# A change to a kernel

A Trainium2 kernel in raw Bass for eight cores. Each change is traced through the code before it is run; then its result is given, and at the end why.

## The inputs

From the reference program:

~~~python
kernel_name = 'mk_cond_resid_d4_seqx_r8_c6db6d'
~~~

The reference program's inputs, by name, type and shape, before any split over the cores:

~~~text
x: float32 [8, 128, 512]
itok_B_1_7: int32 [8]
itok_Bx16_0_63: int32 [8, 16]
itok_B_207_1644: int32 [8]
itok_B_0_2: int32 [8]
pos_BxS: int32 [8, 128]
itok_B_0_7: int32 [8]
mask_BxS_bf1: bool [8, 128]
L0_cond_weight: float32 [512, 512]
L0_cond_bias: float32 [512]
L0_cond_lora_a_weights: float32 [8, 16, 512]
L0_cond_lora_b_weights: float32 [8, 512, 16]
L0_cond_scaling_factors: float32 [8]
L1_cond_Wq: float32 [4096, 512]
L1_cond_Wk: float32 [1024, 512]
L1_cond_Wv: float32 [1024, 512]
L1_cond_Wo: float32 [512, 4096]
L1_cond_q_norm_w: float32 [128]
L1_cond_k_norm_w: float32 [128]
L1_cond_k_cache: float32 [64, 32, 8, 128]
L1_cond_v_cache: float32 [64, 32, 8, 128]
L2_cond_W: float32 [512, 512]
L2_cond_lora_A: float32 [5, 512, 32]
L2_cond_lora_B_w: float32 [512, 32]
L3_cond_wq: float32 [512, 4096]
L3_cond_wk: float32 [512, 1024]
L3_cond_wv: float32 [512, 1024]
L3_cond_wo: float32 [4096, 512]
L3_cond_aq: float32 [8, 512, 16]
L3_cond_bq: float32 [8, 16, 4096]
L3_cond_ak: float32 [8, 512, 16]
L3_cond_bk: float32 [8, 16, 1024]
L3_cond_av: float32 [8, 512, 16]
L3_cond_bv: float32 [8, 16, 1024]
L3_cond_ao: float32 [8, 4096, 16]
L3_cond_bo: float32 [8, 16, 512]
~~~

## The kernel

This version passes the check below. Parts that the changes do not touch are left out, as marked.

~~~python
from contextlib import ExitStack
import numpy as np
import concourse.bass as bass
from concourse import mybir
F32 = mybir.dt.float32
F32R = mybir.dt.float32r
I32 = mybir.dt.int32
U8 = mybir.dt.uint8
ALU = mybir.AluOpType
ACT = mybir.ActivationFunctionType
NCORES = 8
B, S, DM = 8, 128, 512
P = 128
CH = DM // P
HD = 128
HALF = HD // 2
G, HG = 8, 4
QW = HG * HD
KVW = 2 * HD
PW = QW + KVW
PAGES, PSIZE, NPP = 64, 32, 16
CACHE = NPP * PSIZE
CC = CACHE // P
KEYS = CACHE + S
# ... lines 25 to 28 left out
RANK0, RANK2, RANK3 = 16, 32, 16
OW = DM + RANK3
OH = OW // 2
BLOCK = 32
STACK = 3 * BLOCK
# ... lines 34 to 37 left out
FMAX = float(np.finfo(np.float32).max)
LORA_SCALING2 = 16 / 32
# ... lines 40 to 45 left out
W0_AT, WQKV1_AT, W2_AT, WQKV3_AT = 0, 1, 1 + G, 2 + G
IN_SLOTS, OUT_GROUPS = 8, 3
FIRST_SPLIT = WQKV1_AT + 2
ROW_A0, ROW_B0, ROW_A2, ROW_A3, ROW_BO3, ROW_KV = range(6)
N_ROWS = ROW_KV + CC * G // GPG
class Pair:
    def __init__(self, hi, lo):
        self.hi, self.lo = hi, lo
    def __getitem__(self, key):
        return Pair(self.hi[key], self.lo[key])
class AttentionSems:
    def __init__(self, sem, layer):
        self.q_done = sem(layer + "_q_done")
        self.kv_done = sem(layer + "_kv_done")
        self.q_sb = sem(layer + "_q_sb")
# ... lines 61 to 72 left out
        self.norm_done = sem(layer + "_norm_done")
        self.p_t = sem(layer + "_p_t")
        self.p_hi = sem(layer + "_p_hi")
        self.p_lo = sem(layer + "_p_lo")
        self.pv_done = sem(layer + "_pv_done")
        self.o_sb = sem(layer + "_o_sb")
        self.out_done = sem(layer + "_out_done")
class CachedSems(AttentionSems):
    def __init__(self, sem, layer):
# ... lines 82 to 89 left out
        self.vc_lo = sem(layer + "_vc_lo")
        self.summed = sem(layer + "_summed")
        self.scale_done = sem(layer + "_scale_done")
# ... lines 93 to 98 stand in the diff
        self.ao_sb = sem(layer + "_ao_sb")
class DenseSems:
    def __init__(self, sem, layer):
        self.a_in = sem(layer + "_a_in")
        self.a_hi = sem(layer + "_a_hi")
        self.a_split = sem(layer + "_a_split")
        self.b_in = sem(layer + "_b_in")
        self.low_done = sem(layer + "_low_done")
        self.low_sb = sem(layer + "_low_sb")
        self.sum_done = sem(layer + "_sum_done")
        self.x_added = sem(layer + "_x_added")
def build(nc, d, out):
    with ExitStack() as ctx:
        def sb(name, shape, dt=F32):
            return ctx.enter_context(nc.sbuf_tensor(name, shape, dt))
# ... lines 114 to 117 left out
        def sem(name):
            return ctx.enter_context(nc.semaphore(name))
        x = sb("x", [P, DM])
        xT = pair("xT", [P, CH, S])
        xT_f = sb("xT_f", [P, CH, S])
        w_in_st = sb("w_in_st", [P, IN_SLOTS, PW])
        w_in = pair("w_in", [P, 2, CH, PW])
        w_out = sb("w_out", [P, OUT_GROUPS, HG, OW])
# ... lines 126 to 132 left out
        probs = sb("probs", [P, HG, KEYS])
        pT = pair("pT", [P, 3, QW])
        qkv = sb("qkv", [P, PW])
# ... lines 136 to 161 left out
        a0 = sb("a0", [P, CH * RANK0])
        a2_st = sb("a2_st", [P, CH * RANK2])
        a2 = pair("a2", [P, CH * RANK2])
        a3_st = sb("a3_st", [P, CH * 3 * RANK3])
        a3 = pair("a3", [P, CH, 2 * BLOCK])
# ... lines 167 to 172 stand in the diff
        b3_st, b3_hi, b3_lo = (kv_st[:].rearrange("p t c w -> p (t c w)")[:, i * PW:(i + 1) * PW] for i in range(3))
        b3_all = Pair(b3_hi.bitcast(F32R), b3_lo.bitcast(F32R))
        ao_st = sb("ao_st", [P, G, HG * RANK3])
        o_low = sb("o_low", [P, RANK3])
        o_lowT = low[0:RANK3]
        warm = sb("warm", [P, 1])
        neg_half = sb("neg_half", [P, HG + 1])
        tp0, tp1, pq, po = ps("tp0"), ps("tp1"), ps("pq"), ps("po")
        sc = [ps("sc0", 1024), ps("sc1", 1024)]
        kcT_ps, qT_ps, kT_ps1, kT_ps3 = (sc[1][:, 512:1024], sc[1][:, 0:QW], sc[0][:, 512:512 + S],
                                         tp1[:, KVW:KVW + S])
        pkv = tp1[:, 0:KVW]
# ... lines 185 to 191 stand in the diff
            "small_in", "fixed_in", "x_in", "const_in", "attn_in"))
        bias_in, norms_in = sem("bias_in"), sem("norms_in")
        w_in_arrived = [sem(f"w_in_arrived{i}") for i in range(IN_SLOTS)]
        w_out_arrived = [[sem(f"w_out_arrived{i}_{h}") for h in range(HG)] for i in range(OUT_GROUPS)]
        w_in_hi, w_in_split = ([sem(f"{n}{c}") for c in range(CH)] for n in ("w_in_hi", "w_in_split"))
# ... lines 197 to 204 left out
        norms_made, a3_zeroed, a3_hi, a3_split = (sem(n) for n in (
            "norms_made", "a3_zeroed", "a3_hi", "a3_split"))
# ... lines 207 to 212 stand in the diff
        def out_arrived(m, h):
            return w_out_arrived[m % OUT_GROUPS][h], 16 * (m // OUT_GROUPS + 1)
        def in_width(n):
            return DM if n in (W0_AT, W2_AT) else PW
        def in_slot(n, c):
            k = n * CH + c
# ... lines 219 to 225 stand in the diff
                eng.wait_ge(A.kv_done, g + 1)
        def split_count(n):
            return n - FIRST_SPLIT + 1
        def wait_in_free(eng, n):
            if n - 2 >= FIRST_SPLIT:
                wait_multiplied(eng, n - 2)
        def in_hi(eng, copy, n, c):
            slot, arrived = in_slot(n, c)
            wait_in_free(eng, n)
            eng.wait_ge(w_in_arrived[slot], arrived)
            w = in_width(n)
            copy(w_in.hi[:, n % 2, c, 0:w], w_in_st[:, slot, 0:w]).then_inc(w_in_hi[c], 1)
        def in_lo(eng, ops, n, c):
            slot, _ = in_slot(n, c)
            eng.wait_ge(w_in_hi[c], split_count(n))
            w = in_width(n)
            ops.tensor_tensor(w_in.lo[:, n % 2, c, 0:w], w_in_st[:, slot, 0:w],
                              w_in.hi[:, n % 2, c, 0:w].bitcast(F32), ALU.subtract)\
               .then_inc(w_in_split[c], 1)
        def wait_out_free(eng, m, h):
            used = m - OUT_GROUPS
            if used >= 0:
                A, g = (A1, used) if used < G else (A3, used - G)
                eng.wait_ge(A.out_done, HG * g + h + 1)
        def three(outp, left, right, start, stop):
            nc.tensor.matmul(outp, left.hi, right.hi, start=start, stop=False)
            nc.tensor.matmul(outp, left.hi, right.lo, start=False, stop=False)
            return nc.tensor.matmul(outp, left.lo, right.hi, start=False, stop=stop)
        def normalise(ops, first, end):
            p = probs[:, first:end, :]
            r = recip[:, first:end].rearrange("p (h o) -> p h o", o=1).to_broadcast([P, end - first, KEYS])
# ... lines 257 to 262 stand in the diff
        def kv_arrived(g):
            return kv_in[(g // GPG) % 2], 16 * CC * (g // GPG // 2 + 1)
        block = ctx.enter_context(nc.Block())
        @block.sync
        def _(sp):
            def load_in(n):
                src = (d["w0"] if n == W0_AT else d["w2"] if n == W2_AT else
                       d["wqkv1"][n - WQKV1_AT] if n < W2_AT else d["wqkv3"][n - WQKV3_AT])
# ... lines 271 to 273 left out
                for c in range(CH):
                    slot, _ = in_slot(n, c)
                    if used >= FIRST_SPLIT:
                        sp.wait_ge(w_in_split[c], split_count(used))
                    sp.dma_start(w_in_st[:, slot, 0:in_width(n)], src[:, c]).then_inc(w_in_arrived[slot], 16)
            def load_out(m):
                src = d["wo1"][m] if m < G else d["wo3"][m - G]
                for h in range(HG):
                    wait_out_free(sp, m, h)
                    sp.dma_start(w_out[:, m % OUT_GROUPS, h, 0:DM], src[:, h]).then_inc(out_arrived(m, h)[0], 16)
            def place_b3(g):
                if g >= 2:
                    sp.wait_ge(A3.q_done, g - 1)
                    sp.wait_ge(A3.kv_done, g - 1)
                for i, part in enumerate((b3_lo, b3_hi, b3_hi)):
                    for below, lo, hi in ((0, 0, QW + HD), (RANK3, QW + HD, PW)):
                        at = i * BLOCK + below
                        sp.dma_start(b3[at:at + RANK3, g % 2, lo:hi].bitcast(F32),
                                     part[g * RANK3:(g + 1) * RANK3, lo:hi]).then_inc(b3_placed[g % 2], 16)
            sp.dma_start(small[:], d["small"]).then_inc(small_in, 16)
            load_in(W0_AT)
            sp.dma_start(b_dense[RANK0:RANK0 + 1, 0:DM], d["bias"]).then_inc(bias_in, 16)
            sp.dma_start(norm_w[:], d["norms"].to_broadcast([P, 4, HALF])).then_inc(norms_in, 16)
            sp.wait_ge(D0.a_in, 16)
            load_in(WQKV1_AT)
            load_in(WQKV1_AT + 1)
            sp.dma_start(b_dense[0:RANK2, 0:DM], d["b2"]).then_inc(D2.b_in, 16)
            sp.dma_start(attn_u8[:], d["attn"].to_broadcast([P, S])).then_inc(attn_in, 16)
# ... lines 302 to 319 left out
            for half in range(2):
                at = slice(half * DM // 2, (half + 1) * DM // 2)
                sp.wait_ge(x_final, half + 1)
                sp.dma_start(out[:, at], x[:, at]).then_inc(out_stored, 16)
            sp.wait_ge(out_stored, 32)
        @block.tensor
        def _(pe):
            def transposes(outs_ins):
                for o, i in outs_ins:
                    last = nc.tensor.matmul(o, i, ident[:], start=True, stop=True, is_transpose=True)
# ... lines 330 to 345 stand in the diff
                    if flips is not None:
                        pe.wait_ge(t_f, 2 * flips - 1 + c // 2)
                    pe.wait_ge(w_in_arrived[slot], arrived)
                    last = nc.tensor.matmul(bank, xT_f[:, c], w_in_st[:, slot, lo:hi], start=(c == 0),
                                            stop=stop and c == CH - 1)
                    if c == CH - 2 and between is not None:
                        between()
                return last
            def weigh(bank, n, lo, hi, stop, flips=None, between=None):
                for c in range(CH):
                    if flips is not None:
                        pe.wait_ge(t_hi, 2 * (flips - 2) - 1 + c // 2)
                    pe.wait_ge(w_in_split[c], split_count(n))
                    w = w_in[:, n % 2, c, lo:hi]
                    nc.tensor.matmul(bank, xT.hi[:, c], w.hi, start=(c == 0), stop=False)
                    nc.tensor.matmul(bank, xT.hi[:, c], w.lo, start=False, stop=False)
                if flips is not None:
                    pe.wait_ge(t_lo, 2 * (flips - 2))
                if between is not None:
                    between()
                for c in range(CH):
                    last = nc.tensor.matmul(bank, xT.lo[:, c], w_in.hi[:, n % 2, c, lo:hi],
                                            start=False, stop=stop and c == CH - 1)
                return last
            def dense0():
                def low_ranks():
                    pe.wait_ge(D0.a_in, 16)
                    for c in range(CH):
                        last = nc.tensor.matmul(tp1[0:RANK0, 0:S], a0[:, c * RANK0:(c + 1) * RANK0], xT_f[:, c],
                                                start=(c == 0), stop=(c == CH - 1))
                    last.then_inc(D0.low_done, 1)
                weigh_whole(dense_ps, W0_AT, 0, DM, False, 1, low_ranks)
                pe.wait_ge(D0.b_in, 16)
                pe.wait_ge(bias_in, 16)
                pe.wait_ge(half_made, 1)
                pe.wait_ge(D0.low_sb, 1)
                nc.tensor.matmul(dense_ps, low[0:RANK0 + 1], b_dense[0:RANK0 + 1, 0:DM], start=False, stop=True)\
                    .then_inc(D0.sum_done, 1)
                keep_warm(4)
# ... lines 385 to 400 stand in the diff
                def flip_cached(g):
                    pe.wait_ge(*kv_arrived(g))
# ... lines 403 to 420 left out
                def project_q(g):
                    if cached and g >= 2:
                        pe.wait_ge(A.o_sb, g - 1)
# ... lines 424 to 435 left out
                    last.then_inc(A.q_done, 1)
# ... lines 437 to 441 left out
                def flip_q(g):
                    pe.wait_ge(A.roped_done, 2 if cached and g == 0 else 2 * g + 1)
                    transposes([(qT_ps[:, h * P:(h + 1) * P], roped[:, h * HD:(h + 1) * HD])
                                for h in range(HG)]).then_inc(A.qk_t, 1)
                def flip_k(g):
                    pe.wait_ge(A.roped_done, 2 * g + 2)
                    if not cached:
                        pe.wait_ge(A.v_hi, g + 1)
                    transposes([(kT_ps, roped[:, QW:QW + HD])]).then_inc(A.qk_t, 1)
# ... lines 451 to 467 left out
                def project_out(g, heads):
                    banks = ((po[:], 0, DM),) if cached else ((po[:, 0:OH], 0, OH), (po2, OH, OW))
                    m = first_out + g
                    pe.wait_ge(A.o_sb, g + 1)
                    if not cached:
                        pe.wait_ge(A.ao_sb, g + 1)
                    for h in heads:
# ... lines 475 to 486 stand in the diff
                        if cached and g > 0:
                            pe.wait_ge(A.q_sb, min(g + 2, G))
                            pe.wait_ge(A.rope_a, min(g + 3, G + 1))
                        if cached:
                            pe.wait_ge(A.vc_lo, g + 1)
                        pe.wait_ge(A.v_lo, g + 1)
                    pe.wait_ge(A.p_lo, chunks * g + c + 1)
                    three(po[:] if cached and g == 0 else o_ps, v[:, g % 2, c if cached else CC], pT[:, c % 3], c == 0, c == chunks - 1)\
                        .then_inc(A.pv_done, 1)
                def step1(g):
# ... lines 497 to 515 left out
                    pe.wait_ge(A.norm_done, g + 1)
                    flip_p(g, 0)
                    if not last:
                        pe.wait_ge(A.kv_sb, g + 2)
                        pe.wait_ge(A.v_hi, g + 2)
                    flip_p(g, 1)
# ... lines 522 to 532 stand in the diff
                        flip_k(g + 1)
                    times_v(g, 3, NCH)
                    times_v(g, 4, NCH)
                    if last:
                        project_out(g - 1, [3])
                def step3(g):
                    last = g == G - 1
                    pe.wait_ge(A.qk_hi, 2 * g + 2)
# ... lines 541 to 567 stand in the diff
                    project_q(0)
                    keep_warm(16)
                else:
                    project_q(0)
                    project_kv(0)
                    keep_warm(6)
                flip_q(0)
                flip_k(0)
# ... lines 576 to 582 stand in the diff
            flip_x(None)
# ... lines 584 to 590 stand in the diff
            nc.tensor.matmul(tp0[0:RANK3, 0:S], o_low[:], ident[:], start=True, stop=True,
                             is_transpose=True).then_inc(final_t, 1)
            pe.wait_ge(bo_in, 16)
            pe.wait_ge(final_sb, 1)
            for half in range(2):
                at = slice(half * DM // 2, (half + 1) * DM // 2)
                nc.tensor.matmul((tp1, pq)[half][:, 0:DM // 2], o_lowT, b_dense[0:RANK3, at], start=True, stop=True)\
                    .then_inc(final_sum, 1)
        @block.scalar
        def _(act):
            def copy(o, i, **kw):
                return nc.scalar.activation(o, i, ACT.Copy, **kw)
            def flip_whole(n):
                for half in range(2):
                    act.wait_ge(t_done, 2 * n - 1 + half)
                    copy(xT_f[:, 2 * half:2 * half + 2], flipped[half]).then_inc(t_f, 1)
            def flip_hi(n):
                for half in range(2):
                    act.wait_ge(t_done, 2 * n - 1 + half)
                    copy(xT.hi[:, 2 * half:2 * half + 2], flipped[half]).then_inc(t_hi, 1)
            def low_of(D, rank, scale):
                act.wait_ge(D.low_done, 1)
                act.wait_ge(half_made, 1)
                copy(low[0:rank], tp1[0:rank, 0:S], scale=scale).then_inc(D.low_sb, 1)
            def take_kv(A, g):
                if g >= 1:
                    act.wait_ge(A.v_lo, g)
                act.wait_ge(A.kv_done, g + 1)
                copy(qkv[:, QW:PW], pkv).then_inc(A.kv_sb, 1)
                copy(v.hi[:, g % 2, CC, :], pkv[:, HD:KVW]).then_inc(A.v_hi, 1)
# ... lines 621 to 626 stand in the diff
            def values_hi(g):
                act.wait_ge(*kv_arrived(g))
                copy(v.hi[:, g % 2, 0:CC, :], kv_of(g, HD, HD)).then_inc(A1.vc_hi, 1)
            def take_flipped_q(A, g, q):
                act.wait_ge(A.qk_t, 2 * g + 1)
                copy(q, qT_ps).then_inc(A.qk_hi, 1)
            def take_flipped_k(A, g, k, kT_ps):
                act.wait_ge(A.qk_t, 2 * g + 2)
                copy(k, kT_ps).then_inc(A.qk_hi, 1)
            def exp(A, g, h, width):
                act.wait_ge(A.masked, HG * g + h + 1)
                p = probs[:, h, 0:width]
                nc.scalar.activation(p, p, ACT.Exp, bias=neg_max[:, h:h + 1], scale=-1.0,
# ... lines 640 to 646 stand in the diff
                        act.wait_ge(A1.recip_done, 2 * g + h // 2 + 1)
                    copy(probs[:, h, :], probs[:, h, :], scale=recip[:, h:h + 1]).then_inc(A1.scaled, 1)
            def step1(g):
                last = g == G - 1
                between = g > 0 and not last
                if between:
                    in_hi(act, copy, g + 3, 3)
# ... lines 654 to 687 left out
                act.wait_ge(A1.pv_done, NCH * g + NCH)
                copy(o_of(g), po[:] if g == 0 else o_ps1).then_inc(A1.o_sb, 1)
            def split_b3():
                act.wait_ge(b3_in, 16)
                copy(b3_all.hi, b3_st).then_inc(b3_hi_made, 1)
            def step3(g):
                last = g == G - 1
                for h in range(HG):
                    exp(A3, g, h, S)
                if 0 < g < G - 2:
# ... lines 698 to 710 stand in the diff
                if g + 3 < G:
                    in_hi(act, copy, WQKV3_AT + g + 3, 2)
                    in_hi(act, copy, WQKV3_AT + g + 3, 3)
                act.wait_ge(A3.pv_done, g + 1)
                copy(o_of(g), o_ps3).then_inc(A3.o_sb, 1)
            act.dma_start(fixed[:], d["fixed"]).then_inc(fixed_in, 16)
            act.dma_start(x[:], d["x"]).then_inc(x_in, 16)
            act.dma_start(freqs[:], d["freqs"].to_broadcast([P, 2, HALF])).then_inc(const_in, 16)
# ... lines 719 to 723 left out
            act.wait_ge(D0.b_in, 16)
# ... lines 725 to 729 left out
            copy(xT.hi[:], xT_f[:]).then_inc(x1_hi, 1)
            values_hi(0)
            take_q(A1, 0)
            take_flipped_q(A1, 0, qT.hi[:])
            take_flipped_k(A1, 0, kT.hi[:, CACHE:KEYS], kT_ps1)
# ... lines 735 to 744 stand in the diff
            act.wait_ge(low3_done, 1)
            copy(low3_hi_q_kv[:], low3_ps).then_inc(low3_hi, 1)
            act.wait_ge(low3_hi, 1)
            for m in range(2):
# ... lines 749 to 761 stand in the diff
            act.wait_ge(final_t, 1)
            copy(o_lowT, tp0[0:RANK3, 0:S]).then_inc(final_sb, 1)
        @block.vector
        def _(dve):
            vec = nc.vector
            count = [0]
            def link(ins):
                count[0] += 1
                ins.then_inc(dve_step, 1)
                dve.wait_ge(dve_step, count[0])
            def lo_part(dst, src, hi_sem, value, lo_sem):
                dve.wait_ge(hi_sem, value)
                vec.tensor_tensor(dst.lo, src, dst.hi.bitcast(F32), ALU.subtract).then_inc(lo_sem, 1)
            def flip_lo(n):
                for half in range(2):
                    lo_part(xT[:, 2 * half:2 * half + 2], flipped[half], t_hi, 2 * (n - 2) - 1 + half, t_lo)
            def split_a(D, st, dst):
                dve.wait_ge(D.a_in, 16)
                vec.tensor_copy(dst.hi[:], st[:]).then_inc(D.a_hi, 1)
                lo_part(dst[:], st[:], D.a_hi, 1, D.a_split)
            def add_to_x(bank, added):
# ... lines 783 to 788 stand in the diff
            def row_numbers():
                dve.wait_ge(small_in, 16)
                link(vec.tensor_copy(small_f[:], small[:]))
                dve.wait_ge(fixed_in, 16)
                r = small_f[:, 0:N_ROWS]
                link(vec.tensor_tensor(r, r, fixed[:, 0:N_ROWS], ALU.mult))
                link(vec.tensor_tensor(r, r, fixed[:, N_ROWS:2 * N_ROWS], ALU.add))
                vec.tensor_copy(rows[:], r).then_inc(rows_made, 1)
            def turns_of_angles():
                length, at = small_f[:, N_ROWS:N_ROWS + 1], small_f[:, N_ROWS + 1:N_ROWS + 2]
# ... lines 799 to 816 left out
            def tables():
# ... lines 818 to 820 left out
                for t_cos, k in ((cos_q, 0), (cos_k, 1)):
                    vec.tensor_tensor(t_cos[:, 0, 0:HALF], cos1, norm_w[:, 2 * k], ALU.mult)
                    ins = vec.tensor_tensor(t_cos[:, 0, HALF:HD], cos1, norm_w[:, 2 * k + 1], ALU.mult)
# ... lines 824 to 838 left out
            def keys_lo(g):
                lo_part(kT[:, 0:CACHE], kcT_ps, A1.kc_hi, g + 1, A1.kc_lo)
            def q_lo(g):
                lo_part(qT[:], qT_ps, A1.qk_hi, 2 * g + 1, A1.qk_lo)
# ... lines 843 to 849 stand in the diff
                                         table[:, :, lo:hi].to_broadcast([P, n, hi - lo]), ALU.mult)
            def norm_sums(g, heads=range(HG + 1)):
                dve.wait_ge(A1.q_sb, g + 1)
                for h in heads:
                    if h == HG:
                        dve.wait_ge(A1.kv_sb, g + 1)
                    head = qkv[:, h * HD:(h + 1) * HD]
                    again = head if h == HG else pq[:, h * HD:(h + 1) * HD]
                    vec.tensor_tensor_reduce(
                        out=rope_a[:, h * HD:(h + 1) * HD], in0=again, in1=head, scale=1.0 / HD, scalar=EPS,
                        op0=ALU.mult, op1=ALU.add, accum_out=sumsq[:, h:h + 1]).then_inc(A1.summed, 1)
            def norm_sum0(h, scratch):
                head = qkv[:, h * HD:(h + 1) * HD]
                vec.tensor_tensor_reduce(
                    out=scratch, in0=head, in1=head, scale=1.0 / HD, scalar=EPS,
                    op0=ALU.mult, op1=ALU.add, accum_out=sumsq[:, h:h + 1]).then_inc(A1.summed, 1)
            def rope_k0():
                dve.wait_ge(A1.kv_sb, 1)
                norm_sum0(HG, qT3[:, 0:HD])
                product(rope_a, 0, QW, cos_k, 0, HD, 1).then_inc(A1.rope_a, 1)
# ... lines 870 to 873 left out
            def rope_q0():
                dve.wait_ge(A1.q_sb, 1)
                product(rope_a, 0, 0, cos_q, 0, HD, HG)
                product(rope_b, 0, 0, sin_q, HALF, HD, HG).then_inc(A1.rope_a, 1)
                dve.wait_ge(A1.rope_a, 2)
                dve.wait_ge(A1.rope_b, 2)
                vec.tensor_tensor(roped[:, 0:QW], rope_a[:, 0:QW], rope_b[:, 0:QW], ALU.add).then_inc(A1.roped_done, 1)
                for h in range(HG):
                    norm_sum0(h, oT[:, h * HD:(h + 1) * HD])
            def rope1(g):
                dve.wait_ge(A1.summed, (HG + 1) * (g + 1))
                product(rope_a, 0, 0, cos_q, 0, HD, HG, pq)
                product(rope_a, 0, QW, cos_k, 0, HD, 1).then_inc(A1.rope_a, 1)
            def rope_sum1(g):
                dve.wait_ge(A1.rope_a, g + 2)
                dve.wait_ge(A1.rope_b, 2 * g + 2)
                vec.tensor_tensor(roped[:], rope_a[:], rope_b[:], ALU.add).then_inc(A1.roped_done, 1)
            def rope3(g, between=None):
                dve.wait_ge(A3.q_sb, g + 1)
                product(rope_a, 0, 0, cos_3, 0, HD, HG, pq)
                product(rope_b, 0, 0, sin_3, HALF, HD, HG, pq).then_inc(A3.rope_a, 1)
# ... lines 895 to 901 left out
                product(rope_a, 0, QW, cos_3, 0, HD, 1).then_inc(A3.rope_a, 1)
# ... lines 903 to 906 left out
            def least1(g, h):
                dve.wait_ge(A1.score_done, HG * g + h + 1)
                halves = lambda t: t.rearrange("p (t k) -> p t k", t=2)
                vec.tensor_tensor_reduce(
                    out=halves(probs[:, h, :]), in0=halves(sc[h % 2][:])[:, :, 0:KH], in1=halves(mask1[:]),
                    scale=rstd[:, g % 2, h:h + 1], scalar=FMAX, op0=ALU.add, op1=ALU.min,
                    accum_out=neg_max[:, h:h + 1]).then_inc(A1.masked, 1)
            def step1(g):
                last = g == G - 1
                dve.wait_ge(A1.scale_done, g + 1)
                least1(g, 0)
# ... lines 918 to 926 stand in the diff
                if g == 0:
                    in_lo(dve, vec, g + 3, 3)
# ... lines 929 to 931 left out
                normalise(vec, 3 if last else 2, HG).then_inc(A1.norm_done, 1)
# ... lines 933 to 948 left out
                if not last:
                    k_lo(g + 1)
                    if g > 0:
                        in_lo(dve, vec, g + 3, 3)
            def step3(g):
                last = g == G - 1
                dve.wait_ge(A3.score_done, g + 1)
                for h in range(HG):
                    vec.tensor_tensor_reduce(
# ... lines 958 to 965 stand in the diff
                p = probs[:, :, 0:S]
                vec.tensor_tensor(p, p, recip[:].rearrange("p (h o) -> p h o", o=1).to_broadcast([P, HG, S]),
# ... lines 968 to 973 stand in the diff
                if 0 < g < G - 2:
                    in_lo(dve, vec, WQKV3_AT + g + 2, 2)
                if g > 0:
                    p_lo(A3, g, 0, 1)
                if 0 < g < G - 2:
                    in_lo(dve, vec, WQKV3_AT + g + 2, 3)
# ... lines 980 to 995 left out
            dve.wait_ge(x1_hi, 1)
            vec.tensor_tensor(xT.lo[:], xT_f[:], xT.hi[:].bitcast(F32), ALU.subtract).then_inc(x1_lo, 1)
# ... lines 998 to 1012 stand in the diff
            dve.wait_ge(low3_hi, 1)
            for m in range(2):
                at = slice(m * BLOCK, (m + 1) * BLOCK)
                vec.tensor_tensor(low3[2 * BLOCK:STACK, m], low3_ps[at], low3_hi_q_kv[at].bitcast(F32),
                                  ALU.subtract).then_inc(low3_lo, 1)
# ... lines 1018 to 1024 left out
            dve.wait_ge(A3.out_done, HG * G)
            vec.tensor_copy(o_low[:], po2[:, DM - OH:OH]).then_inc(final_low, 1)
            vec.tensor_tensor(x[:, 0:OH], x[:, 0:OH], po[:, 0:OH], ALU.add)
            link(vec.tensor_tensor(x[:, OH:DM], x[:, OH:DM], po2[:, 0:DM - OH], ALU.add))
            for half in range(2):
                at = slice(half * DM // 2, (half + 1) * DM // 2)
                dve.wait_ge(final_sum, half + 1)
                vec.tensor_tensor(x[:, at], x[:, at], (tp1, pq)[half][:, 0:DM // 2], ALU.add).then_inc(x_final, 1)
        @block.gpsimd
        def _(pool):
# ... lines 1035 to 1041 left out
            def sines1():
# ... lines 1043 to 1045 left out
                for t_sin, k in ((sin_q, 0), (sin_k, 1)):
                    gp.tensor_tensor(t_sin[:, 0, 0:HALF], sin1, norm_n[:, k], ALU.mult)
                    ins = gp.tensor_tensor(t_sin[:, 0, HALF:HD], sin1, norm_w[:, 2 * k], ALU.mult)
                ins.then_inc(tables_made, 1)
            def tables3():
# ... lines 1051 to 1054 left out
                gp.tensor_copy(sin_3[:, 0, HALF:HD], sin3).then_inc(tables_made, 1)
            def split_values(g):
                pool.wait_ge(A1.vc_hi, g + 1)
                dst = v[:, g % 2, 0:CC, :]
                gp.tensor_tensor(dst.lo, kv_of(g, HD, HD), dst.hi.bitcast(F32), ALU.subtract).then_inc(A1.vc_lo, 1)
            def split_v(A, g):
                pool.wait_ge(A.v_hi, g + 1)
                dst = v[:, g % 2, CC, :]
                gp.tensor_tensor(dst.lo, qkv[:, QW + HD:PW], dst.hi.bitcast(F32), ALU.subtract).then_inc(A.v_lo, 1)
# ... lines 1064 to 1068 left out
            def rope0():
                pool.wait_ge(A1.kv_sb, 1)
                rope_part(QW, 1, sin_k, 0, HALF)
                rope_part(QW, 1, sin_k, HALF, HD).then_inc(A1.rope_b, 1)
# ... lines 1073 to 1079 left out
                pool.wait_ge(A1.q_sb, 1)
                rope_part(0, HG, sin_q, 0, HALF).then_inc(A1.rope_b, 1)
                pool.wait_ge(A1.summed, HG + 1)
                gp.tensor_tensor(rstd[:, 0, 0:HG], sumsq[:, 0:HG], neg_half[:, 0:HG], ALU.pow).then_inc(A1.scale_done, 1)
            def rope1(g):
                pool.wait_ge(A1.q_sb, g + 1)
                for at, n, sin in ((0, HG, sin_q), (QW, 1, sin_k)):
# ... lines 1087 to 1089 left out
                    rope_part(at, n, sin, HALF, HD).then_inc(A1.rope_b, 1)
                pool.wait_ge(A1.summed, (HG + 1) * (g + 1))
                gp.tensor_tensor(rstd[:, g % 2, :], sumsq[:], neg_half[:], ALU.pow).then_inc(A1.scale_done, 1)
                if g > 1:
                    pool.wait_ge(A1.rope_b, 2 * g + 2)
                    pool.wait_ge(A1.rope_a, g + 2)
                    gp.tensor_tensor(roped[:], rope_a[:], rope_b[:], ALU.add).then_inc(A1.roped_done, 1)
# ... lines 1097 to 1100 left out
            def rope3(g):
                pool.wait_ge(A3.q_sb, g + 1)
                rope_part(0, HG, sin_3, 0, HALF).then_inc(A3.rope_b, 1)
                pool.wait_ge(A3.kv_sb, g + 1)
                rope_part(QW, 1, sin_3, 0, HALF)
                rope_part(QW, 1, sin_3, HALF, HD).then_inc(A3.rope_b, 1)
# ... lines 1107 to 1128 left out
            def split_b3():
                pool.wait_ge(b3_hi_made, 1)
                gp.tensor_tensor(b3_all.lo, b3_st, b3_hi, ALU.subtract).then_inc(b3_split, 1)
            def place_ao(g):
                used = g - OUT_GROUPS
                if used >= 0:
                    pool.wait_ge(A3.out_done, HG * (used + 1))
# ... lines 1136 to 1148 left out
            def split_a3():
# ... lines 1150 to 1153 left out
                for to, at in places:
                    gp.tensor_copy(a3.hi[:, :, to], src[:, :, at]).then_inc(a3_hi, 1)
# ... lines 1156 to 1169 left out
            gather(a0[:], d["a0"], ROW_A0).then_inc(D0.a_in, 16)
            gather(b_dense[0:RANK0], d["b0"], ROW_B0, RANK0).then_inc(D0.b_in, 16)
# ... lines 1172 to 1182 left out
            for g in range(G):
                step1(g)
                if g == 4:
                    gather(a2_st[:], d["a2"], ROW_A2).then_inc(D2.a_in, 16)
                    gather(a3_st[:], d["a3"], ROW_A3).then_inc(a3_in, 16)
                if g == 5:
# ... lines 1189 to 1191 left out
                    gp.affine_select(out=mask3[:], in_=mask3[:], compare_op=ALU.is_ge, fill=0.0, base=0,
                                     pattern=[[-1, S]], channel_multiplier=1).then_inc(mask3_made, 1)
                if g == 7:
                    split_a3()
            split_b3()
            pool.wait_ge(ao_in, 16)
# ... lines 1198 to 1204 stand in the diff
            pool.wait_ge(tables_made, 2)
            rope3(0)
            split_v(A3, 0)
            for c in range(2):
                in_lo(pool, gp, WQKV3_AT + 2, c)
            for g in range(G):
                step3(g)
def kernel(**inputs):
# ... lines 1213 to 1225 left out
    half = np.arange(HALF, dtype=np.float32)
# ... lines 1227 to 1234 left out
    for t in range(G // GPG):
        at = slice(ROW_KV + t * CC, ROW_KV + (t + 1) * CC)
# ... lines 1237 to 1289 left out
~~~

## The check

Each version is built for the chip and then run in the instruction-level simulator with its race detector on. The run must end, and the outputs must be finite and agree with the reference within bounds. A version can fail by a data race, a semaphore race, a deadlock, NaN or inf, wrong values, a read of memory that it has not written, or a refusal by the build. The simulator fills memory that was never written with NaN and refuses most reads of bytes that still belong to an earlier tile.

## Change 1, to the kernel above

~~~diff
--- before.py
+++ after.py
@@ -93,6 +93,7 @@
         self.scaled = sem(layer + "_scaled")
         self.pool_scaled = sem(layer + "_pool_scaled")
         self.x_added = sem(layer + "_x_added")
+        self.last_half = sem(layer + "_last_half")
 class AdaptedSems(AttentionSems):
     def __init__(self, sem, layer):
         super().__init__(sem, layer)
@@ -167,6 +168,8 @@
         b_dense = sb("b_dense", [RANK2, DM + 1])
         lora_scale = b_dense[0:RANK0, DM:DM + 1]
         low = sb("low", [RANK2, S])
+        low2 = sb("low2", [STACK, S], F32R)
+        b2 = sb("b2", [STACK, DM], F32R)
         low3_hi_q_kv = sb("low3_hi_q_kv", [2 * BLOCK, S], F32R)
         low3 = sb("low3", [STACK, 2, S], F32R)
         b3 = sb("b3", [STACK, 2, PW], F32R)
@@ -185,7 +188,10 @@
         o_ps1, o_ps3 = pq[:], sc[1][:, 512:1024]
         po2 = sc[0][:, 512:512 + OH]
         pT_ps = [tp0[:], tp1[:], sc[0][:, 0:512], tp0[:], tp1[:]]
+        pT_last = pT_ps[0:3] + [sc[1][:, 0:512], sc[1][:, 512:1024]]
         dense_ps = sc[0][:, 0:DM]
+        last_ps, dense2_ps = ([t[:, at:at + DM // 2] for at in (0, 512)] for t in (sc[1], sc[0]))
+        low2_ps = pq[0:RANK2, 0:S]
         low3_ps = tp0[0:2 * BLOCK, 0:S]
         flipped = [bank[:, 0:2 * S].rearrange("p (c s) -> p c s", c=2) for bank in (tp0, tp1)]
         small_in, fixed_in, x_in, const_in, attn_in = (sem(n) for n in (
@@ -207,6 +213,8 @@
         t_done, t_f, t_hi, t_lo = sem("t_done"), sem("t_f"), sem("t_hi"), sem("t_lo")
         x1_hi, x1_lo = sem("x1_hi"), sem("x1_lo")
         low3_done, low3_hi, low3_lo = sem("low3_done"), sem("low3_hi"), sem("low3_lo")
+        b2_scaled, b2_hi, b2_split, low2_hi, low2_lo = (sem(n) for n in (
+            "b2_scaled", "b2_hi", "b2_split", "low2_hi", "low2_lo"))
         final_low, final_t, final_sb, final_sum, x_final, out_stored = (sem(n) for n in (
             "final_low", "final_t", "final_sb", "final_sum", "x_final", "out_stored"))
         D0, A1, D2, A3 = DenseSems(sem, "d0"), CachedSems(sem, "a1"), DenseSems(sem, "d2"), AdaptedSems(sem, "a3")
@@ -219,7 +227,7 @@
             return k % IN_SLOTS, 16 * (k // IN_SLOTS + 1)
         def wait_multiplied(eng, n):
             if n in (W0_AT, W2_AT):
-                eng.wait_ge((D0 if n == W0_AT else D2).sum_done, 1)
+                eng.wait_ge((D0 if n == W0_AT else D2).sum_done, 1 if n == W0_AT else 2)
             else:
                 A, g = (A1, n - WQKV1_AT) if n < W2_AT else (A3, n - WQKV3_AT)
                 eng.wait_ge(A.q_done, g + 1)
@@ -257,6 +265,8 @@
             return ops.tensor_tensor(p, p, r, ALU.mult)
         def o_of(g):
             return roped[:, 0:QW] if g == G - 1 else oT[:]
+        def flipped_p(cached, g, c):
+            return (pT_last if cached and g == G - 1 else pT_ps)[c]
         def kv_of(g, at, width):
             lo = (g % GPG) * KVW + at
             return kv_st[:, (g // GPG) % 2, :, lo:lo + width]
@@ -330,16 +340,14 @@
                 return last
             def keep_warm(n):
                 transposes([(po[:, 0:P], ident[:])] * n)
+            def flip_half(half, added):
+                if added is not None:
+                    pe.wait_ge(added, half + 1)
+                transposes([(flipped[half][:, i], x[:, (2 * half + i) * P:(2 * half + i + 1) * P])
+                            for i in range(2)]).then_inc(t_done, 1)
             def flip_x(added):
                 for half in range(2):
-                    if added is not None:
-                        pe.wait_ge(added, half + 1)
-                    transposes([(flipped[half][:, i], x[:, (2 * half + i) * P:(2 * half + i + 1) * P])
-                                for i in range(2)]).then_inc(t_done, 1)
-            def low_rank(bank, a, cols, last_of):
-                for c in range(CH):
-                    last = three(bank, a[:, cols(c)], xT[:, c], c == 0, c == CH - 1)
-                last.then_inc(last_of, 1)
+                    flip_half(half, added)
             def weigh_whole(bank, n, lo, hi, stop, flips=None, between=None):
                 for c in range(CH):
                     slot, arrived = in_slot(n, c)
@@ -385,16 +393,47 @@
                 flip_x(D0.x_added)
                 keep_warm(5)
             def dense2():
-                def low_ranks():
-                    pe.wait_ge(D2.a_split, 1)
-                    low_rank(tp1[0:RANK2, 0:S], a2, lambda c: slice(c * RANK2, (c + 1) * RANK2), D2.low_done)
-                weigh(dense_ps, W2_AT, 0, DM, False, 3, low_ranks)
-                pe.wait_ge(D2.b_in, 16)
-                pe.wait_ge(D2.low_sb, 1)
-                nc.tensor.matmul(dense_ps, low[0:RANK2], b_dense[0:RANK2, 0:DM], start=False, stop=True)\
-                    .then_inc(D2.sum_done, 1)
+                halves = [slice(0, DM // 2), slice(DM // 2, DM)]
+                def of_hi(c, half):
+                    w = w_in[:, W2_AT % 2, c, halves[half]]
+                    nc.tensor.matmul(dense2_ps[half], xT.hi[:, c], w.hi, start=(c == 0), stop=False)
+                    nc.tensor.matmul(dense2_ps[half], xT.hi[:, c], w.lo, start=False, stop=False)
+                def of_lo(half):
+                    for c in range(CH):
+                        nc.tensor.matmul(dense2_ps[half], xT.lo[:, c], w_in.hi[:, W2_AT % 2, c, halves[half]],
+                                         start=False, stop=False)
+                def low_rank(c):
+                    return three(low2_ps, a2[:, c * RANK2:(c + 1) * RANK2], xT[:, c], c == 0, c == CH - 1)
+                pe.wait_ge(t_hi, 1)
+                for c in range(2):
+                    pe.wait_ge(w_in_split[c], split_count(W2_AT))
+                    for half in range(2):
+                        of_hi(c, half)
+                flip_half(1, A1.x_added)
+                pe.wait_ge(D2.a_split, 1)
+                pe.wait_ge(t_lo, 1)
+                for c in range(2):
+                    low_rank(c)
+                pe.wait_ge(t_hi, 2)
+                for c in range(2, CH):
+                    pe.wait_ge(w_in_split[c], split_count(W2_AT))
+                    of_hi(c, 0)
+                pe.wait_ge(t_lo, 2)
+                for c in range(2, CH):
+                    last = low_rank(c)
+                last.then_inc(D2.low_done, 1)
+                for c in range(2, CH):
+                    of_hi(c, 1)
+                for half in range(2):
+                    of_lo(half)
+                    if half == 0:
+                        pe.wait_ge(b2_hi, 2)
+                        pe.wait_ge(b2_split, 1)
+                        pe.wait_ge(low2_hi, 2)
+                        pe.wait_ge(low2_lo, 1)
+                    nc.tensor.matmul(dense2_ps[half], low2[:], b2[:, halves[half]], start=False, stop=True)\
+                        .then_inc(D2.sum_done, 1)
                 flip_x(D2.x_added)
-                keep_warm(5)
             def attention(A, cached):
                 first_in, first_out = (WQKV1_AT, 0) if cached else (WQKV3_AT, G)
                 o_ps, kT_ps = (o_ps1, kT_ps1) if cached else (o_ps3, kT_ps3)
@@ -475,12 +514,28 @@
                         pe.wait_ge(*out_arrived(m, h))
                         for bank, lo, hi in banks:
                             last = nc.tensor.matmul(bank, o_of(g)[:, h * HD:(h + 1) * HD], w_out[:, m % OUT_GROUPS, h, lo:hi],
-                                                    start=(g == 0 and h == 0), stop=(g == G - 1 and h == HG - 1))
+                                                    start=(g == 0 and h == 0),
+                                                    stop=(g == (G - 2 if cached else G - 1) and h == HG - 1))
                         last.then_inc(A.out_done, 1)
+                def project_last():
+                    g = G - 1
+                    pe.wait_ge(A.o_sb, G)
+                    for half in range(2):
+                        at = slice(half * DM // 2, (half + 1) * DM // 2)
+                        for h in range(HG):
+                            pe.wait_ge(*out_arrived(g, h))
+                            last = nc.tensor.matmul(last_ps[half], o_of(g)[:, h * HD:(h + 1) * HD],
+                                                    w_out[:, g % OUT_GROUPS, h, at], start=(h == 0), stop=(h == HG - 1))
+                            if half == 1:
+                                last.then_inc(A.out_done, 1)
+                            elif h == HG - 1:
+                                last.then_inc(A.last_half, 1)
+                            if half == 1 and h == 1:
+                                flip_half(0, A.x_added)
                 def flip_p(g, c):
-                    if c >= 3:
+                    if c >= 3 and g < G - 1:
                         pe.wait_ge(A.p_lo, NCH * g + c - 2)
-                    transposes([(pT_ps[c][:, h * P:(h + 1) * P], probs[:, h, c * P:(c + 1) * P])
+                    transposes([(flipped_p(cached, g, c)[:, h * P:(h + 1) * P], probs[:, h, c * P:(c + 1) * P])
                                 for h in range(HG)]).then_inc(A.p_t, 1)
                 def times_v(g, c, chunks):
                     if c == 0:
@@ -522,11 +577,15 @@
                     if g >= 1 and not last:
                         project_out(g - 1, [3])
                     flip_p(g, 2)
+                    if last:
+                        flip_p(g, 3)
+                        flip_p(g, 4)
                     times_v(g, 0, NCH)
-                    flip_p(g, 3)
+                    if not last:
+                        flip_p(g, 3)
                     times_v(g, 1, NCH)
-                    flip_p(g, 4)
                     if not last:
+                        flip_p(g, 4)
                         flip_q(g + 1)
                     times_v(g, 2, NCH)
                     if not last:
@@ -541,27 +600,19 @@
                     scores(g, range(HG))
                     if not last:
                         project_q(g + 1)
-                    if g == 0:
-                        pe.wait_ge(A.norm_done, g + 1)
-                        flip_p(g, 0)
-                    if not last:
                         project_kv(g + 1)
                     if g >= 1:
                         project_out(g - 1, [0, 1])
-                    if g > 0:
-                        pe.wait_ge(A.norm_done, g + 1)
-                        flip_p(g, 0)
+                    pe.wait_ge(A.norm_done, g + 1)
+                    flip_p(g, 0)
                     if not last:
                         flip_q(g + 1)
-                        if g > 0:
-                            flip_k(g + 1)
+                        flip_k(g + 1)
                     if g > 0:
                         project_out(g - 1, [2] if last else [2, 3])
                     times_v(g, 0, 1)
                     if last:
                         project_out(g - 1, [3])
-                    if g == 0:
-                        flip_k(g + 1)
                 if cached:
                     project_kv(0)
                     flip_cached(0)
@@ -576,7 +627,10 @@
                 keep_warm(12 if cached else 4)
                 for g in range(G):
                     (step1 if cached else step3)(g)
-                project_out(G - 1, range(HG))
+                if cached:
+                    project_last()
+                else:
+                    project_out(G - 1, range(HG))
             pe.wait_ge(ident_made, 2)
             keep_warm(14)
             pe.wait_ge(x_in, 16)
@@ -584,7 +638,6 @@
             keep_warm(24)
             dense0()
             attention(A1, True)
-            flip_x(A1.x_added)
             dense2()
             attention(A3, False)
             pe.wait_ge(final_low, 1)
@@ -621,6 +674,17 @@
             def take_q(A, g):
                 act.wait_ge(A.q_done, g + 1)
                 copy(qkv[:, 0:QW], pq[:]).then_inc(A.q_sb, 1)
+            def take_q3(g):
+                act.wait_ge(A3.q_done, g + 1)
+                second = lambda t: t[:, 0:QW].rearrange("p (h e) -> p h e", e=HD)[:, :, HALF:HD]
+                copy(second(qkv), second(pq)).then_inc(A3.q_sb, 1)
+            def split_b2():
+                act.wait_ge(D2.b_in, 16)
+                copy(b_dense[0:RANK2, 0:DM], b_dense[0:RANK2, 0:DM], scale=LORA_SCALING2).then_inc(b2_scaled, 1)
+                act.wait_ge(b2_scaled, 1)
+                copy(b2[0:RANK2], b_dense[0:RANK2, 0:DM]).then_inc(b2_hi, 1)
+                act.wait_ge(b2_hi, 1)
+                copy(b2[RANK2:2 * RANK2], b2[0:RANK2].bitcast(F32)).then_inc(b2_hi, 1)
             def keys_hi(g):
                 act.wait_ge(A1.kc_t, g + 1)
                 copy(kT.hi[:, 0:CACHE], kcT_ps).then_inc(A1.kc_hi, 1)
@@ -640,7 +704,7 @@
                                      accum_out=denom[:, h:h + 1]).then_inc(A.exp_done, 1)
             def p_hi(A, g, c, chunks):
                 act.wait_ge(A.p_t, chunks * g + c + 1)
-                copy(pT.hi[:, c % 3, :], pT_ps[c]).then_inc(A.p_hi, 1)
+                copy(pT.hi[:, c % 3, :], flipped_p(A is A1, g, c)).then_inc(A.p_hi, 1)
             def scale_heads(g, heads):
                 for h in heads:
                     if h % 2 == 0:
@@ -698,13 +762,9 @@
                     for c in range(2):
                         in_hi(act, copy, WQKV3_AT + g + 2, c)
                 if not last:
-                    take_q(A3, g + 1)
-                if g == 0:
-                    p_hi(A3, g, 0, 1)
-                if not last:
+                    take_q3(g + 1)
                     take_kv(A3, g + 1)
-                if g > 0:
-                    p_hi(A3, g, 0, 1)
+                p_hi(A3, g, 0, 1)
                 if not last:
                     take_flipped_q(A3, g + 1, qT3[:])
                     take_flipped_k(A3, g + 1, kT3[:], kT_ps3)
@@ -735,10 +795,15 @@
             in_hi(act, copy, WQKV1_AT + 2, 2)
             for g in range(G):
                 step1(g)
+                if g == 2:
+                    split_b2()
             for c in range(CH):
                 in_hi(act, copy, WQKV3_AT, c)
             flip_hi(3)
-            low_of(D2, RANK2, LORA_SCALING2)
+            act.wait_ge(D2.low_done, 1)
+            copy(low2[0:RANK2], low2_ps).then_inc(low2_hi, 1)
+            act.wait_ge(low2_hi, 1)
+            copy(low2[2 * RANK2:STACK], low2[0:RANK2].bitcast(F32)).then_inc(low2_hi, 1)
             flip_hi(4)
             for c in range(2):
                 in_hi(act, copy, WQKV3_AT + 1, c)
@@ -749,13 +814,13 @@
                 hi = low3_hi_q_kv[m * BLOCK:(m + 1) * BLOCK].bitcast(F32)
                 for part in range(2):
                     copy(low3[part * BLOCK:(part + 1) * BLOCK, m], hi).then_inc(low3_hi, 1)
-            take_q(A3, 0)
+            take_q3(0)
             take_kv(A3, 0)
-            for c in range(2, CH):
+            for c in range(2):
                 in_hi(act, copy, WQKV3_AT + 2, c)
             take_flipped_q(A3, 0, qT3[:])
             take_flipped_k(A3, 0, kT3[:], kT_ps3)
-            for c in range(2):
+            for c in range(2, CH):
                 in_hi(act, copy, WQKV3_AT + 2, c)
             for g in range(G):
                 step3(g)
@@ -783,6 +848,11 @@
                 for half in range(2):
                     at = slice(half * DM // 2, (half + 1) * DM // 2)
                     vec.tensor_tensor(x[:, at], x[:, at], bank[:, at], ALU.add).then_inc(added, 1)
+            def add_halves(banks, sums, added):
+                for half, (made, value) in enumerate(sums):
+                    at = slice(half * DM // 2, (half + 1) * DM // 2)
+                    dve.wait_ge(made, value)
+                    vec.tensor_tensor(x[:, at], x[:, at], banks[half], ALU.add).then_inc(added, 1)
             def add_sum(D):
                 dve.wait_ge(D.sum_done, 1)
                 add_to_x(dense_ps, D.x_added)
@@ -843,7 +913,7 @@
             def k_lo(g):
                 lo_part(kT[:, CACHE:KEYS], kT_ps1, A1.qk_hi, 2 * g + 2, A1.qk_lo)
             def p_lo(A, g, c, chunks):
-                lo_part(pT[:, c % 3, :], pT_ps[c], A.p_hi, chunks * g + c + 1, A.p_lo)
+                lo_part(pT[:, c % 3, :], flipped_p(A is A1, g, c), A.p_hi, chunks * g + c + 1, A.p_lo)
             def product(dst, src, at, table, lo, hi, n, whole=qkv):
                 view = lambda t, a: t[:, at:at + n * HD].rearrange("p (h e) -> p h e", e=HD)[:, :, a:a + hi - lo]
                 return vec.tensor_tensor(view(dst, lo), view(whole, src),
@@ -918,9 +988,12 @@
                 least1(g, 1)
                 if g == 0:
                     in_lo(dve, vec, g + 3, 2)
+                if last:
+                    least1(g, 2)
                 dve.wait_ge(A1.exp_done, HG * g + 2)
                 vec.reciprocal(recip[:, 0:2], denom[:, 0:2]).then_inc(A1.recip_done, 1)
-                least1(g, 2)
+                if not last:
+                    least1(g, 2)
                 least1(g, 3)
                 if 0 < g and not last:
                     in_lo(dve, vec, g + 3, 2)
@@ -958,8 +1031,6 @@
                         out=probs[:, h, 0:S], in0=sc[0][:, h * S:(h + 1) * S], in1=mask3[:], scale=-SCALE,
                         scalar=FMAX, op0=ALU.add, op1=ALU.min, accum_out=neg_max[:, h:h + 1])\
                        .then_inc(A3.masked, 1)
-                if g == 0:
-                    in_lo(dve, vec, WQKV3_AT + 2, 2)
                 dve.wait_ge(A3.exp_done, HG * g + HG)
                 vec.reciprocal(recip[:], denom[:]).then_inc(A3.recip_done, 1)
                 dve.wait_ge(A3.recip_done, g + 1)
@@ -968,6 +1039,7 @@
                                   ALU.mult).then_inc(A3.norm_done, 1)
                 if g == 0:
                     rope3(g + 1, lambda: p_lo(A3, g, 0, 1))
+                    in_lo(dve, vec, WQKV3_AT + 2, 2)
                     in_lo(dve, vec, WQKV3_AT + 2, 3)
                 elif not last:
                     rope3(g + 1)
@@ -998,15 +1070,24 @@
             token_mask()
             for g in range(G):
                 step1(g)
-            split_a(D2, a2_st, a2)
-            dve.wait_ge(A1.out_done, HG * G)
-            add_to_x(po[:], A1.x_added)
+                if g == 2:
+                    dve.wait_ge(b2_hi, 1)
+                    vec.tensor_tensor(b2[2 * RANK2:STACK], b_dense[0:RANK2, 0:DM], b2[0:RANK2].bitcast(F32),
+                                      ALU.subtract).then_inc(b2_split, 1)
+                if g == G - 2:
+                    split_a(D2, a2_st, a2)
+            dve.wait_ge(A1.out_done, HG * (G - 1))
+            link(vec.tensor_tensor(x[:], x[:], po[:], ALU.add))
+            add_halves(last_ps, ((A1.last_half, 1), (A1.out_done, HG * G)), A1.x_added)
             flip_lo(3)
             for c in range(2, CH):
                 in_lo(dve, vec, WQKV3_AT, c)
+            dve.wait_ge(low2_hi, 1)
+            vec.tensor_tensor(low2[RANK2:2 * RANK2], low2_ps, low2[0:RANK2].bitcast(F32), ALU.subtract)\
+               .then_inc(low2_lo, 1)
+            add_halves(dense2_ps, ((D2.sum_done, 1), (D2.sum_done, 2)), D2.x_added)
             dve.wait_ge(mask3_made, 2)
             vec.tensor_scalar(mask3[:], mask3[:], -1.0, FMAX, ALU.add, ALU.mult).then_inc(mask3_made, 1)
-            add_sum(D2)
             flip_lo(4)
             for c in range(2, CH):
                 in_hi(dve, vec.tensor_copy, WQKV3_AT + 1, c)
@@ -1198,7 +1279,7 @@
             place_ao(0)
             for c in range(2):
                 in_lo(pool, gp, WQKV3_AT, c)
-            pool.wait_ge(D2.sum_done, 1)
+            pool.wait_ge(b2_split, 1)
             gather(b_dense[0:RANK3, 0:DM], d["bo3"], ROW_BO3, RANK3).then_inc(bo_in, 16)
             for c in range(2):
                 in_lo(pool, gp, WQKV3_AT + 1, c)
~~~

### Trace

1. Hunks in order:
   - `last_half` semaphore added.
   - SBUF `low2` [96,128] and `b2` [96,512].
   - PSUM names: `pT_last` (chunks 3 and 4 in the two banks of `sc[1]`), `last_ps` (`sc[1]` at columns 0 and 512), `dense2_ps` (`sc[0]` at 0 and 512), `low2_ps` in `pq`.
   - Five b2/low2 semaphores. `wait_multiplied` for W2 now waits `sum_done` 2.
   - `flipped_p` selector. `flip_x` is split into `flip_half`.
   - `dense2` is rewritten in halves.
   - `project_out` stop flag, and new `project_last`. `flip_p` drops its `p_lo` wait at g=7.
   - PE step2 at g=7 moves `flip_p(g, 3)` and `flip_p(g, 4)` ahead of `times_v(g, 0)`.
   - PE step3 order at g=0.
   - ACT: `take_q3`, `split_b2`, `p_hi` source, step3 order, low2 copies, in_hi order.
   - DVE: `add_halves`, `p_lo` source, `least1` order, moved `in_lo`, b2 and low2 low parts.
   - Pool: `gather` of bo3 now waits `b2_split`.

2. b2 and low2 arithmetic. `b2` rows 0-31 hold hi, 32-63 hi and 64-95 lo. `low2` rows 0-31 hold hi, 32-63 lo and 64-95 hi. The product is hi·hi + lo·hi + hi·lo, and all 96 rows are written. PE waits `b2_hi` 2, `b2_split` 1, `low2_hi` 2 and `low2_lo` 1, so every row is covered. The scale 0.5 now sits in b2 and was removed from the low copy, so it is applied once.

3. Can the bo3 gather overwrite `b_dense` too early? It waits `b2_split`, whose DVE instruction waited `b2_hi` 1. The ACT readers of `b_dense[0:RANK2, 0:DM]` are the scaling copy and the first hi copy, and both finish by `b2_hi` 1. The second hi copy reads only `b2`. Closed.

4. `low2_ps` lies in `pq`, last used as `o_ps1`. ACT's copy of it increments `o_sb` to 8, and `project_last` waits `A.o_sb, G` before dense2 begins. `dense2_ps` in `sc[0]`: bank 0 held pT chunk 2. PE waits `t_hi` 1, which follows `x_added` 1, and DVE produces that after its p_lo calls. ACT's p_hi precedes its flip_hi. That placement is ordered.

5. Accumulation in dense2. Each half has its own bank. `start=(c == 0)` opens bank 0 at c=0, half=0 and bank 1 at c=0, half=1. No second start lands in either, and `low2_ps` opens its own group in `pq`. `sum_done` reaches 2 after half 1. `add_halves` waits 1 and then 2, reading a closed bank each time.

6. `project_last`. `last_ps[0]` overwrites pT chunk 3's bank and `last_ps[1]` chunk 4's. `o_sb` 8 follows `pv_done` 40, which follows `p_lo` 40, so both p_hi and p_lo are done reading. `last_half` reaches 1 at h=3 of half 0. `out_done` rises 28→32 in half 1. DVE first waits `HG * (G - 1)` = 28 for `po`, which receives its last write with g=6. Counts agree.

7. Can `flip_p(7, 3)` write `sc[1]` bank 0 while scores are still being read? Chunk 0 waits `norm_done` 8, which depends on all heads' exp and therefore on `masked` from each `least1`. Both `sc` tensors have been read by then. Dropping the `p_lo` wait is harmless for PSUM, because chunks 3 and 4 no longer reuse tp0 and tp1.

8. The SBUF ring behind it is `pT = pair("pT", [P, 3, QW])`, indexed `c % 3` in every version. Chunk 3 reuses slot 0 and chunk 4 reuses slot 1. What keeps p_hi(g,3) from overwriting slot 0 before `times_v(g, 0)` has read it? The helper waits only `act.wait_ge(A.p_t, chunks * g + c + 1)`, which is 39 for g=7, c=3.

9. A middle trip, g=3. PE issues flip_p 2, `times_v(g, 0)`, flip_p 3 (p_t 19), `times_v(g, 1)`, flip_p 4 (p_t 20). The Trainium skill's TensorE page states that matmuls start and complete in program order. So p_t 19 implies the reads of slot 0 are complete, and p_t 20 implies the same for slot 1. The chunk 0, 1 and 2 writes of the next g follow their slots' readers in the same manner.

10. The last trip, g=7. PE issues flip_p 2 (p_t 38), flip_p 3 (39), flip_p 4 (40), then `times_v(g, 0)`. p_t 39 and 40 fire with no `times_v` of g=7 before them. ACT may pass its wait for 39 and write `pT.hi[:, 0]` while PE's three matmuls of chunk 0 have yet to read `pT[:, 0]`. PE's own wait is `p_lo` 36, a lower bound that does not hold ACT back. ACT has already finished p_hi(7,0), and nothing in p_hi(7,3) refers to `pv_done`.

11. The low half has the same hole. `p_lo(A1, 7, 3)` waits `p_hi` 39 and writes `pT.lo[:, 0]`, read by `three(...)` as `right.lo`. Chunk 4 against slot 1 repeats it, since `times_v(7, 1)` comes after p_t 40.

12. Could another wait on ACT close it? Lines 654 to 687 of ACT's step1 and 933 to 948 of DVE's are left out and the diff does not alter them. The only printed `pv_done` wait is `NCH * g + NCH` = 40, ahead of the o_of copy and thus after all p_hi. `in_hi` waits concern `q_done`, and conversion for n=10 onward sits after the loop. In the version before, the order in step 9 made a `pv_done` wait unnecessary, so the printed code gives no such edge. The question stays open in favour of a race.

13. Remaining places, briefly. `take_q3` copies only the second half of each q head. Pool's q parts target 0:HALF from that half, and DVE takes its q products from `pq`. `norm_sums` belongs to A1 and uses `take_q`. In step3 at g=0, `flip_k(1)` waits for the rope whose `between` is p_lo(0). That needs p_hi(0), which needs flip_p(0), already issued. No cycle appears. The split semaphores per c still rise one value per n.

14. The new PSUM placement, dense2 and the b2 path hold up. The fault is the reordering at g=7, which removed the only visible ordering between `times_v(7, 0)` / `times_v(7, 1)` reading `pT` slots 0 and 1 and the p_hi/p_lo writes of chunks 3 and 4. The simulator's race detector is expected to report unordered write and read of `pT`, ahead of any value comparison. The reservation is an unseen `pv_done` wait in the omitted lines.

Verdict before the run: it fails with a data race (chance of passing: 14 in 100).

### Result

The version failed with a data race.

~~~text
RaceCondition: Single-core race (core 0)
WRITE(pT_hi) without proper synchronization with prior op READ(pT_hi) which is DVE instruction #296, but this WRITE is only synchronized with DVE instructions through #295.
Prior Instruction I-3382 : DVE TensorTensor wait:S[a1_p_hi]>=36 out=[dt.float32r@pT_lo_set:[[1536, 128], [1, 512]]] in=[dt.float32@tp0_set:[[512, 128], [1, 512]], dt.float32@pT_hi_set:[[1536, 128], [1, 512]]] op=AluOpType.subtract  update:S[a1_p_lo]++1
Current Instruction I-2638 : ACT Activation wait:S[a1_p_t]>=39 out=[dt.float32r@pT_hi_set:[[1536, 128], [1, 512]]] in=[dt.float32@sc1_set:[[1024, 128], [1, 512]], 0, 1, 0] func=ActivationFunctionType.Copy  update:S[a1_p_hi]++1
~~~

## Trying a fix

Step 10 found the overwritten slot; the message names a reader that it did not. DVE instruction #296 is `p_lo(A1, 7, 0)`: it waits `a1_p_hi` 5·7+0+1 = 36 and reads `pT.hi` slot 0. ACT's write is `p_hi(A1, 7, 3)`, which waits `a1_p_t` 39, and 3 % 3 is slot 0 again. The condition `g < G - 1` removed PE's wait for `p_lo` 36 before that flip, and the move ahead of `times_v(g, 0)` removed the matmul's order too. Chunk 4 on slot 1 is alike. A repair must order the rewrite after both readers. `pv_done` 36 and 37 do so, since each `times_v` first waits `p_lo` 36 or 37. The wait belongs on ACT: PE keeps its early flips, and `p_lo` inherits the order through `p_hi`.

~~~diff
--- before.py
+++ after.py
@@ -705,4 +705,6 @@
             def p_hi(A, g, c, chunks):
                 act.wait_ge(A.p_t, chunks * g + c + 1)
+                if c >= 3:
+                    act.wait_ge(A.pv_done, chunks * g + c - 2)
                 copy(pT.hi[:, c % 3, :], flipped_p(A is A1, g, c)).then_inc(A.p_hi, 1)
             def scale_heads(g, heads):
~~~

Before chunks 3 and 4 reach `pT`, ACT now waits until the products of chunks 0 and 1 are complete, which covers DVE's and PE's reads. No cycle is expected: those products need only lower chunks, and in earlier trips PE issues them before the flips anyway. Later `pv_done` increments come from the same in-order engine. The remaining risk is a second fault hidden in the rewritten `dense2`, the b2 path or left-out lines; none shows in the printed code. Chance of passing: 85 in 100.

The patched version passed the check.

The run confirms the repair under the check; the patched version was not run on a chip. It cures the fault: at g = 7 the new wait ties the rewrite to both readers, and PE keeps its early flips. At g = 7 ACT's chunk 3 copy now comes after `times_v(7, 0)`, and its chunk 4 copy after `times_v(7, 1)`. For g < 7 PE's order already implies it. "Those products need only lower chunks" is false: chunk 0 also waits `v_lo`, `vc_lo`, `q_sb` and `rope_a`.

## Why change 1 failed

The deciding rule, from the message, is that a write must be synchronized with the prior read of the same bytes. The Trainium skill's architecture overview calls unsynchronized concurrent access to one memory a real hazard, so a chip could read wrong `pT` data (not run).

Before the change two things protected slots 0 and 1: PE's own `p_lo` wait ahead of `flip_p(g, 3)` and `flip_p(g, 4)`, and the place of `times_v` in PE's order before each of those flips. The first covered only DVE's read; the second covered PE's reads and, since `times_v` itself waits for `p_lo`, DVE's read as well.

The trace in hindsight. The verdict before the run was right. Step 10 decided it: `p_t` 39 no longer follows any chunk 0 consumer. It paired ACT with PE's matmuls, while the message names DVE's low-part read. The PE pairs in steps 10 and 11 went unreported; by the printed code they are real, and the patched version orders them too.

Step 14's "removed the only visible ordering" holds for the PE reads that it names, but the step is incomplete: it leaves out DVE's read of `pT.hi`. For that read the dropped `pe.wait_ge(A.p_lo, NCH * g + c - 2)` was a second edge, which step 7 weighed for PSUM only. Step 12, "The only printed `pv_done` wait", is false: `act.wait_ge(A3.pv_done, g + 1)` is printed too, though on layer 3's semaphore. Its "`in_hi` waits concern `q_done`" is incomplete: they also wait for `kv_done` and `w_in_arrived`, neither of which counts a reader of `pT`. Step 1, "PE step2": the printed function is `step1`.

The result settles step 12's doubt over omitted waits for chunk 3. Step 13's rope claims rest partly on left-out lines.

To carry over. When flips are hoisted or a wait is dropped because PSUM banks became separate, check every SBUF ring fed from those banks: each slot's rewrite still needs an edge from all its readers, including the engine that forms the low part.
